# A change to a kernel

A Trainium2 kernel in Tile for eight cores. Each change is traced through the code before it is run; then its result is given, and at the end why.

## The inputs

From the reference program:

~~~python
kernel_name = 'mk_xattn_ffn_d1_seqx_r4_84ec20'
~~~

The reference program's inputs, by name, type and shape, before any split over the cores:

~~~text
x: bfloat16 [32, 112, 512]
ctx_2048: bfloat16 [32, 375, 512]
mask_BxSxS2_ff0: bfloat16 [32, 112, 375]
L0_xattn_wq: bfloat16 [512, 512]
L0_xattn_bq: bfloat16 [512]
L0_xattn_wk: bfloat16 [512, 512]
L0_xattn_bk: bfloat16 [512]
L0_xattn_wv: bfloat16 [512, 512]
L0_xattn_bv: bfloat16 [512]
L0_xattn_wo: bfloat16 [512, 512]
L0_xattn_bo: bfloat16 [512]
L0_ffn_gate_up_proj: bfloat16 [8, 704, 512]
L0_ffn_down_proj: bfloat16 [8, 512, 352]
L0_ffn_router_w: bfloat16 [8, 512]
~~~

## The kernel

This version passes the check below. Parts that the changes do not touch are left out, as marked.

~~~python
import contextlib
import numpy as np
from concourse import mybir
import concourse.bass as bass
from concourse.masks import make_identity
from concourse.libnrt import logical_to_physical_core_id, get_dma_mask_from_physical, PhysicalAddress
BF = mybir.dt.bfloat16
F16 = mybir.dt.float16
F32 = mybir.dt.float32
I32 = mybir.dt.int32
AF = mybir.ActivationFunctionType
OP = mybir.AluOpType
AX = mybir.AxisListType
ET = mybir.EngineType
NB, N, C, L, H, D = 4, 112, 512, 375, 16, 32
E, HID = 8, 352
LP = 384
LC = [128, 128, 119]
MAGIC = 1536.0
ISD = float(np.float32(1.0 / np.sqrt(D)))
SHIFT = 36.0
SUM_LO, SUM_HI = 1e-26, 1e35
MASK_HI, MASK_LO, MASK_OFF = 4.0, -80.0, -1000.0
FORCE_SLOW = False
def input_shard_spec():
    A = ("core_a", "core_b", "hbm")
    return {"x": (A, None, None), "ctx_2048": (A, None, None), "mask_BxSxS2_ff0": (A, None, None)}
def kernel(tc, ins, outs):
# ... lines 29 to 31 left out
    W = {k: ins["L0_xattn_" + k] for k in ("wq", "wk", "wv", "wo", "bq", "bk", "bv", "bo")}
    gup, dp, rw = ins["L0_ffn_gate_up_proj"], ins["L0_ffn_down_proj"], ins["L0_ffn_router_w"]
    outr = out.rearrange("(r b) n c -> r b n c", b=NB)
    pieces = [(0, 2), (2, 3), (3, 4)]
    gath = [nc.dram_tensor(f"gath{b0}", [8, b1 - b0, N, C], BF) for b0, b1 in pieces]
    with contextlib.ExitStack() as st:
        cst = st.enter_context(tc.sbuf_pool(name="cst", bufs=1))
        psM = st.enter_context(tc.psum_pool(name="psM", bufs=2))
        psT = st.enter_context(tc.psum_pool(name="psT", bufs=2))
        sb = st.enter_context(tc.sbuf_pool(name="att", bufs=1))
        gT = cst.tile([128, E, 4, 2 * HID], BF, name="gT")
        dT = cst.tile([128, E, 3, C], BF, name="dT")
        x1 = cst.tile([N, NB, C], F32, name="x1")
        hT = cst.tile([128, 4, NB * N], BF, name="hT")
        cwT = cst.tile([E, NB * N], BF, name="cwT")
        identb = cst.tile([128, 128], BF, name="identb")
        identh = cst.tile([128, 128], F16, name="identh")
        identf = cst.tile([128, 128], F32, name="identf")
        onesf = cst.tile([128, 128], F32, name="onesf")
        sp = contextlib.ExitStack()
        pr = sp.enter_context(tc.sbuf_pool(name="prep", bufs=1))
        xn = sb.tile([N, NB, C], BF, name="xn")
        ofa = sb.tile([128, NB * C], F32, name="ofa")
        wo_n = ofa[:, :2 * C].bitcast(BF).rearrange("p (j c) -> p j c", j=4)
        wo_q = ofa[:, 2 * C:].bitcast(F16).rearrange("p (j c) -> p j c", j=4)
        wn = {"wq": pr.tile([128, 4, C], BF, name="n_wq"), "wo": wo_n}
        wT = {k: sb.tile([128, 4, C], BF, name="T_" + k) for k in ("wk", "wv", "wo")}
        wT["wq"] = pr.tile([128, 4, C], BF, name="T_wq")
        cTs = sb.tile([128, NB, 4, LP], BF, name="cT")
        cT = [cTs[:, b] for b in range(NB)]
        cO = [0, 0, 0, LP - L]
        ctxf = ctx.rearrange("b l c -> (b l) c")
        mk = sb.tile([N, NB, LP], BF, name="mk")
        pb = pr.tile([128, 2, 4], BF, name="pb")
        bvb = sb.tile([128, C], BF, name="bvb")
        bob = sb.tile([128, C], BF, name="bob")
        rwn = sb.tile([E, C], BF, name="rwn")
        nc.gpsimd.memset(mk[:, :, L:], 0.0)
        make_identity(nc, identb[:])
        nc.sync.dma_start(out=xn[:], in_=x.rearrange("b n c -> n b c"))
        nc.scalar.dma_start(out=wn["wq"][:], in_=W["wq"].rearrange("(j p) c -> p j c", p=128))
        def load_ctx(b):
            nc.sync.dma_start_transpose(out=cT[b], in_=ctxf[b * L - cO[b]:b * L - cO[b] + LP])
        nc.sync.dma_start_transpose(out=wT["wk"][:], in_=W["wk"][:, :])
        load_ctx(0)
        nc.sync.dma_start_transpose(out=wT["wv"][:], in_=W["wv"][:, :])
        load_ctx(1)
        nc.sync.dma_start(out=wn["wo"], in_=W["wo"].rearrange("(j p) c -> p j c", p=128))
        nc.sync.dma_start(out=mk[:, :, :L], in_=mask.rearrange("b n l -> n b l"))
        load_ctx(2)
        load_ctx(3)
        for e in range(E):
            nc.sync.dma_start_transpose(out=gT[:, e], in_=gup[e])
            nc.sync.dma_start_transpose(out=dT[:, e, 0:2], in_=dp[e, :, 0:256])
            nc.sync.dma_start_transpose(out=dT[:, e, 2:3], in_=dp[e, :, 224:352])
        nc.gpsimd.dma_start(out=pb[:, 0], in_=W["bq"].rearrange("(j p) -> p j", p=128))
        nc.gpsimd.dma_start(out=pb[:, 1], in_=W["bk"].rearrange("(j p) -> p j", p=128))
        nc.gpsimd.dma_start(out=rwn[:], in_=rw[:, :])
        nc.gpsimd.dma_start(out=bob[:], in_=W["bo"][:].partition_broadcast(128))
        nc.gpsimd.dma_start(out=bvb[:], in_=W["bv"][:].partition_broadcast(128))
        nc.vector.tensor_copy(out=identh[:], in_=identb[:])
        nc.vector.tensor_copy(out=identf[:], in_=identb[:])
        nc.gpsimd.memset(onesf[:], 1.0)
        consts = cst.tile([128, 4], F32, name="consts")
        nc.gpsimd.memset(consts[:, 0:1], -SHIFT)
        nc.gpsimd.memset(consts[:, 1:2], -MAGIC)
        nc.gpsimd.memset(consts[:, 2:3], float(np.e))
        nc.gpsimd.memset(consts[:, 3:4], MAGIC)
        mhalf = cst.tile([128, 4], F32, name="mhalf")
        nc.gpsimd.memset(mhalf[:], -0.5)
        okone = cst.tile([128, 1], BF, name="okone")
        nc.gpsimd.memset(okone[:], 1.0)
        iot = cst.tile([128, E], F32, name="iot")
        for e in range(E):
            nc.gpsimd.memset(iot[:, e:e + 1], float(e))
        kT = sb.tile([128, NB, 4, LP], BF, name="kT")
        V = sb.tile([128, 3, NB * H, D + 1], BF, name="V")
        qT = sb.tile([128, NB, 4, N], BF, name="qT")
# ... lines 110 to 113 left out
        rsum = sb.tile([N, NB, H], F32, name="rsum")
        def quant_scales(pool, am, rows, ncol, tag):
            s = pool.tile([128, ncol], F32, name="s_" + tag)
            inv = pool.tile([128, ncol], F32, name="i_" + tag)
            nc.vector.tensor_scalar(out=s[:rows], in0=am, scalar1=1.0 / 127.0, scalar2=1e-8, op0=OP.mult, op1=OP.max)
            nc.vector.reciprocal(out=inv[:rows], in_=s[:rows])
            return s, inv
        T = dict(PE=0.0, ACT=0.0, DVE=0.0, POOL=0.0)
        R = {}
        taken = dict(mm=0, tr=0, S=0, gu=0)
        depth = dict(mm=2, tr=2, S=2, gu=3)
        streams = []
        HOP = 0.2
        def slot(kind):
            return f"{kind}.{taken[kind] % depth[kind]}"
        def take(kind):
            t = slot(kind)
            taken[kind] += 1
            R.pop(t, None)
            return t
        def use(eng, us, *made):
            T[eng] += us
            for t in made:
                R[t] = T[eng] + HOP
        def reset():
            top = max(T.values())
            for e in T:
                T[e] = top
            for kind in depth:
                for i in range(depth[kind]):
                    R[f"{kind}.{i}"] = 0.0
        def begins(want):
            eng, deps = want
            t = T[eng]
            for d in deps:
                d = d() if callable(d) else slot(d) if d in depth else d
                if d not in R:
                    return None
                t = max(t, R[d])
            return t
        def step(stream):
            eng, t = stream[1][0], begins(stream[1])
            T[eng] = t
            stream[1] = next(stream[2], None)
            if stream[1] is None:
                streams.remove(stream)
        def start(pri, task):
            want = next(task, None)
            if want is not None:
                streams.append([pri, want, task])
                streams.sort(key=lambda x: x[0])
        def run_all():
            while streams:
                able = [(begins(x[1]), x) for x in streams]
                able = [x for x in able if x[0] is not None]
                first = min(x[0] for x in able)
                step(next(x for t, x in able if t <= first + 0.25))
        def tick():
            again = True
            while again:
                again = False
                for x in list(streams):
                    t = begins(x[1])
                    if t is not None and t <= T["PE"] + 0.15:
                        step(x)
                        again = True
        def mm_tile():
            return psM.tile([128, C], F32, name="mm")
        def fold_max(src, rows, op1, op2, dst, tag):
            f1 = pr.tile([128, 4, 256], BF, name="f1")
            f2 = pr.tile([128, 4, 128], BF, name="f2")
            nc.vector.tensor_tensor(out=f1[:rows], in0=src[:rows, :, :256], in1=src[:rows, :, 256:], op=op1)
            nc.vector.tensor_tensor(out=f2[:rows], in0=f1[:rows, :, :128], in1=f1[:rows, :, 128:], op=op2)
            nc.vector.tensor_reduce(out=dst, in_=f2[:rows], axis=AX.X, op=op2)
        sw, inv_w, qh_w = {}, {}, {}
        def w_absmax(k):
            f = pr.tile([128, 4, C], BF, name="wf")
            nc.scalar.activation(out=f[:], in_=wn[k][:], func=AF.Abs)
            return f
        def w_scales(k, f):
            am = sb.tile([128, 4], F32, name="am_" + k)
            fold_max(f, 128, OP.max, OP.max, am[:], k)
            sw[k], inv_w[k] = quant_scales(sb, am[:], 128, 4, k)
        def w_quant(k, js, on_act=True):
            if k not in qh_w:
                qh_w[k] = pr.tile([128, 4, C], F16, name="qh")
            for j in js:
                if on_act:
                    nc.scalar.activation(out=qh_w[k][:, j], in_=wn[k][:, j], func=AF.Identity, bias=consts[:, 3:4], scale=inv_w[k][:, j:j + 1])
                else:
                    nc.vector.tensor_scalar(out=qh_w[k][:, j], in0=wn[k][:, j], scalar1=inv_w[k][:, j:j + 1], scalar2=MAGIC, op0=OP.mult, op1=OP.add)
        def w_transpose(k, ch):
            t = psT.tile([128, 2, C], F16, name="tr")
            for cj in range(2):
                for oj in range(4):
                    nc.tensor.transpose(t[:, cj, oj * 128:(oj + 1) * 128], qh_w[k][:, oj, (2 * ch + cj) * 128:(2 * ch + cj + 1) * 128], identh[:])
            nc.scalar.activation(out=wT[k][:, 2 * ch:2 * ch + 2], in_=t[:], func=AF.Identity, bias=consts[:, 1:2])
        def projK(b, o):
            p, t = mm_tile(), f"k{b}.{o}"
            free = take("mm")
            for k in range(4):
                nc.tensor.matmul(p[:, :L], lhsT=wT["wk"][:, k, o * 128:(o + 1) * 128], rhs=cT[b][:, k, cO[b]:cO[b] + L], start=(k == 0), stop=(k == 3))
            use("PE", 0.77, t)
            eng = "DVE" if b and T["DVE"] + 0.3 < T["ACT"] else "ACT"
            yield eng, [t]
            if eng == "DVE":
                nc.vector.tensor_scalar(out=kT[:, b, o, :L], in0=p[:, :L], scalar1=biasf[:, 1, o:o + 1], scalar2=None, op0=OP.add)
            else:
                nc.scalar.activation(out=kT[:, b, o, :L], in_=p[:, :L], func=AF.Identity, bias=biasf[:, 1, o:o + 1])
            use(eng, 0.5, free, f"K{b}.{o}")
        def projV(b, k):
            p, t = mm_tile(), f"v{b}.{k}"
            free = take("mm")
            for kk in range(4):
                nc.tensor.matmul(p[:LC[k]], lhsT=cT[b][:, kk, cO[b] + k * 128:cO[b] + k * 128 + LC[k]], rhs=wT["wv"][:, kk], start=(kk == 0), stop=(kk == 3))
            pv3 = p[:LC[k]].rearrange("p (h d) -> p h d", d=D)
            use("PE", 1.05, t)
            eng = "DVE" if T["DVE"] < T["ACT"] else "ACT"
            yield eng, [t]
            Vo = V[:LC[k], k, b * H:(b + 1) * H, :D]
            if eng == "DVE":
                nc.vector.tensor_copy(out=Vo, in_=pv3)
            else:
                nc.scalar.copy(out=Vo, in_=pv3)
            use(eng, 0.57, free, f"V{b}.{k}")
        ms = contextlib.ExitStack()
        ms.enter_context(tc.manual_schedule(engines={ET.PE, ET.Activation, ET.DVE, ET.Pool, ET.SP}))
        biasf = sb.tile([128, 2, 4], F32, name="biasf")
        nc.gpsimd.tensor_scalar(out=biasf[:, 1], in0=pb[:, 1], scalar1=1.0, scalar2=None, op0=OP.mult)
        nc.gpsimd.tensor_scalar(out=biasf[:, 0], in0=pb[:, 0], scalar1=ISD, scalar2=None, op0=OP.mult)
        wf = w_absmax("wq")
        st6 = pr.tile([N, NB, 6], F32, name="st6")
        mv = sb.tile([N, NB, 2], F32, name="mv")
        for b in range(NB):
            nc.vector.bn_stats(out=st6[:, b], in_=xn[:, b])
        for b in range(NB):
            nc.vector.bn_aggr(out=mv[:, b], in_=st6[:, b])
        rstd = pr.tile([N, NB], F32, name="rstd")
        nc.vector.tensor_scalar(out=rstd[:], in0=mv[:, :, 1], scalar1=1e-5, scalar2=None, op0=OP.add)
        nc.gpsimd.tensor_tensor(out=rstd[:], in0=rstd[:], in1=mhalf[:N], op=OP.pow)
        w_scales("wq", wf)
        mx = pr.tile([N, 2, NB], F32, name="mx")
        fold_max(xn, N, OP.max, OP.max, mx[:, 0], "a")
        fold_max(xn, N, OP.min, OP.min, mx[:, 1], "b")
        a2 = pr.tile([N, 2, NB], F32, name="a2")
        nc.vector.tensor_tensor(out=a2[:, 0], in0=mx[:, 0], in1=mv[:, :, 0], op=OP.subtract)
        nc.vector.tensor_tensor(out=a2[:, 1], in0=mv[:, :, 0], in1=mx[:, 1], op=OP.subtract)
        aa = pr.tile([N, NB], F32, name="aa")
        nc.vector.tensor_tensor(out=aa[:], in0=a2[:, 0], in1=a2[:, 1], op=OP.max)
        nc.vector.tensor_tensor(out=aa[:], in0=aa[:], in1=rstd[:], op=OP.mult)
        sx, ivx = quant_scales(sb, aa[:], N, NB, "x")
        nc.vector.tensor_tensor(out=ivx[:N], in0=ivx[:N], in1=rstd[:], op=OP.mult)
        qb = pr.tile([N, NB], F32, name="qb")
        nc.vector.tensor_tensor(out=qb[:], in0=ivx[:N], in1=mv[:, :, 0], op=OP.mult)
        nc.vector.tensor_scalar(out=qb[:], in0=qb[:], scalar1=-1.0, scalar2=MAGIC, op0=OP.mult, op1=OP.add)
        qx = pr.tile([N, NB, C], F16, name="qx")
        for b in range(NB):
            nc.vector.tensor_scalar(out=qx[:, b], in0=xn[:, b], scalar1=ivx[:N, b:b + 1], scalar2=qb[:, b:b + 1], op0=OP.mult, op1=OP.add)
        dg = pr.tile([N, NB, N], F32, name="dg")
        for b in range(NB):
            nc.gpsimd.tensor_scalar(out=dg[:, b], in0=identf[:N, :N], scalar1=sx[:N, b:b + 1], scalar2=ISD, op0=OP.mult, op1=OP.mult)
        w_quant("wq", (0, 1))
        list(projK(0, 0))
        list(projK(0, 1))
        w_quant("wq", (2, 3))
        list(projK(0, 2))
        list(projK(0, 3))
        w_transpose("wq", 0)
        w_transpose("wq", 1)
        xT = pr.tile([128, 4, NB * N], BF, name="xT")
        for half in range(2):
            t = psT.tile([128, 2, C], F16, name="tr")
            for jj in range(2):
                for b in range(NB):
                    nc.tensor.transpose(t[:, jj, b * N:(b + 1) * N], qx[:, b, (2 * half + jj) * 128:(2 * half + jj + 1) * 128], identh[:N, :N])
            if half == 0:
                nc.vector.tensor_scalar(out=xT[:, 0:2], in0=t[:, :, :NB * N], scalar1=-MAGIC, scalar2=None, op0=OP.add)
            else:
                nc.scalar.activation(out=xT[:, 2:4], in_=t[:, :, :NB * N], func=AF.Identity, bias=consts[:, 1:2])
        sxp = mm_tile()
        nc.tensor.matmul(sxp[:, :NB * N], lhsT=onesf[:N], rhs=dg[:].rearrange("p b n -> p (b n)"), start=True, stop=True)
        sxb = pr.tile([128, NB * N], F32, name="sxb")
        nc.vector.tensor_copy(out=sxb[:], in_=sxp[:, :NB * N])
        for o in range(4):
            p = mm_tile()
            for k in range(4):
                nc.tensor.matmul(p[:, :NB * N], lhsT=wT["wq"][:, k, o * 128:(o + 1) * 128], rhs=xT[:, k], start=(k == 0), stop=(k == 3))
            qf = pr.tile([128, NB * N], F32, name="qf", bufs=2)
            nc.vector.scalar_tensor_tensor(out=qf[:], in0=p[:, :NB * N], scalar=sw["wq"][:, o:o + 1], in1=sxb[:], op0=OP.mult, op1=OP.mult)
            nc.scalar.activation(out=qT[:, :, o], in_=qf[:].rearrange("p (b n) -> p b n", n=N), func=AF.Identity, bias=biasf[:, 0, o:o + 1])
        rwT = sb.tile([128, 4, E], BF, name="rwT")
        rwp = psT.tile([128, 2, C], BF, name="tr")
        for j in range(4):
            nc.tensor.transpose(rwp[:, 0, j * E:(j + 1) * E], rwn[:, j * 128:(j + 1) * 128], identb[:E, :E])
        nc.vector.tensor_copy(out=rwT[:], in_=rwp[:, 0, :4 * E].rearrange("p (j e) -> p j e", e=E))
        sp.close()
        wk3 = st.enter_context(tc.sbuf_pool(name="wk3", bufs=2, reuse_waits="tile"))
        swo = sb.tile([128, C], F32, name="swo")
        def prep_wo():
            am = sb.tile([128, 4], F32, name="am_wo")
            yield "DVE", ["wo"]
            for j in range(4):
                nc.vector.tensor_reduce(out=am[:, j:j + 1], in_=wn["wo"][:, j], axis=AX.X, op=OP.max, apply_absolute_value=True)
                use("DVE", 0.6)
                yield "DVE", []
            s, inv = quant_scales(sb, am[:], 128, 4, "wo")
            use("DVE", 0.5)
            for j in range(4):
                nc.vector.tensor_scalar(out=wo_q[:, j], in0=wn["wo"][:, j], scalar1=inv[:, j:j + 1], scalar2=MAGIC, op0=OP.mult, op1=OP.add)
            use("DVE", 0.9, "wo_q")
            dgo = wk3.tile([128, C], F32, name="yf", bufs=1)
            yield "POOL", ["wo_q"]
            for j in range(4):
                nc.gpsimd.tensor_scalar(out=dgo[:, j * 128:(j + 1) * 128], in0=identf[:], scalar1=s[:, j:j + 1], scalar2=None, op0=OP.mult)
            use("POOL", 2.3, "dgo")
            for ch in range(2):
                yield "PE", ["wo_q", "tr"]
                free = take("tr")
                t = psT.tile([128, 2, C], F16, name="tr")
                for cj in range(2):
# ... lines 334 to 351 left out
        def small(n, cols, dt=F32):
            return wk3.tile([N, cols], dt, name=n)
        def post(b, slow=False):
# ... lines 355 to 363 left out
            qo = wk3.tile([N, C], F16, name="qo")
# ... lines 365 to 368 left out
            t = psT.tile([128, 2, C], F16, name="tr")
# ... lines 370 to 374 left out
            oT = wk3.tile([128, 4, N], BF, name="oT")
# ... lines 376 to 387 left out
            yf = wk3.tile([128, C], F32, name="yf", bufs=1)
# ... lines 389 to 404 left out
            hb = wk3.tile([N, C], BF, name="hb")
# ... lines 406 to 409 left out
            t = psT.tile([128, 2, C], BF, name="tr")
# ... lines 411 to 445 left out
            t = psT.tile([128, 2, C], BF, name="tr")
# ... lines 447 to 451 left out
        def normalise(O, nh, sums, dst):
            rc = wk3.tile([N, 8], F32, name="rc")
            nc.vector.tensor_copy(out=sums, in_=O[:N, :, D])
            nc.vector.reciprocal(out=rc[:, :nh], in_=sums)
            nc.vector.tensor_tensor(out=dst.rearrange("p (h d) -> p h d", d=D), in0=O[:N, :, :D], in1=rc[:, :nh].unsqueeze(2).to_broadcast([N, nh, D]), op=OP.mult)
        def slow_attn(b, sl):
            with tc.For_i(0, 4) as g:
                qs = sl.tile([128, N], BF, name="qs")
                nc.vector.tensor_copy(out=qs[:], in_=qT[:, bass.ds(b, 1), bass.ds(g, 1), :])
                ks = sl.tile([128, LP], BF, name="ks")
                nc.vector.tensor_copy(out=ks[:], in_=kT[:, bass.ds(b, 1), bass.ds(g, 1), :])
                for j in range(4):
                    S = mm_tile()
                    nc.tensor.matmul(S[:N, :L], lhsT=qs[32 * j:32 * j + 32, :], rhs=ks[32 * j:32 * j + 32, :L], start=True, stop=True, tile_position=(32 * j, 0))
                    sm = sl.tile([N, L], F32, name="sm")
# ... lines 467 to 470 left out
                    pn = sl.tile([N, L], BF, name="pn")
                    nc.scalar.activation(out=pn[:], in_=sm[:], func=AF.Exp, bias=nm[:])
                    t = psT.tile([128, 2, C], BF, name="tr")
                    for k in range(3):
                        nc.tensor.transpose(t[:LC[k], 0, k * N:(k + 1) * N], pn[:, k * 128:k * 128 + LC[k]], identb[:N, :N])
                    pT = sl.tile([128, 3, N], BF, name="pT")
                    for k in range(3):
                        nc.vector.tensor_copy(out=pT[:LC[k], k], in_=t[:LC[k], 0, k * N:(k + 1) * N])
                    O = mm_tile()
# ... lines 480 to 484 left out
                    nc.vector.tensor_tensor(out=o, in0=o, in1=bvb[:N, bass.ds((g * 4 + j) * D, D)], op=OP.add)
        fb = st.enter_context(tc.sbuf_pool(name="ffn", bufs=2, reuse_waits="tile"))
        HO = [0, 128, 224]
        CH = 3 * E
        NP = CH // 2
        at = [fb.tile([128, CH, 128], BF, name="at0", bufs=1)[:], cTs[:, 2:4].rearrange("p b j l -> p (b j l)").rearrange("p (c n) -> p c n", n=128)]
        okv = at[0].rearrange("p c n -> p (c n)")
        okm = okv[:N, :NB * LP].rearrange("p (b l) -> p b l", b=NB)
        okt = okv[:N, NB * LP:(NB + 2) * LP].rearrange("p (b l) -> p b l", b=2)
        outt = wT["wk"][:N]
        cbs, Ys, hs = {}, {}, {}
        def weights(b, e):
            yield "PE", [f"cwT{b}", "mm"]
            free = take("mm")
            cp = mm_tile()
            for i in range(4):
                nc.tensor.matmul(cp[:, i * N:(i + 1) * N], lhsT=identb[:E, e + i:e + i + 1].to_broadcast([E, 128]), rhs=cwT[:, b * N:b * N + N], start=True, stop=True)
            use("PE", 0.23, f"cp{b}.{e}")
            yield "ACT", [f"cp{b}.{e}"]
            cb = fb.tile([128, 4 * N], BF, name="cb", bufs=4)
            nc.scalar.copy(out=cb[:], in_=cp[:, :4 * N])
            use("ACT", 0.43, free, f"cb{b}.{e}")
            for i in range(4):
                yield "DVE", [f"cb{b}.{e}"] + ([f"used{b - 1}.{e + i - 2}"] if b and e + i > 1 else [])
                h = fb.tile([128, 4, N], BF, name="hs", bufs=10)
                nc.vector.tensor_tensor(out=h[:], in0=hT[:, :, b * N:b * N + N], in1=cb[:, i * N:(i + 1) * N].unsqueeze(1).to_broadcast([128, 4, N]), op=OP.mult)
                hs[b, e + i] = h
                use("DVE", 0.3, f"hs{b}.{e + i}")
        last_exp = []
        late_psum = []
        def gu_kind():
            return slot("gu" if late_psum else "mm")
        def gate_up(b, i):
            es = sorted({2 * i // 3, (2 * i + 1) // 3})
            yield "PE", [gu_kind, f"hT{b}"] + (["at0"] if b == 0 else []) + [f"hs{b}.{e}" for e in es]
            if late_psum:
                free = take("gu")
                gu = late_psum[0].tile([128, 4 * 128], F32, name="gu", bufs=3)
            else:
                free = take("mm")
                gu = mm_tile()
            gu = gu[:].rearrange("p (s n) -> p s n", s=4)
            for s in range(4):
                e, j = divmod(2 * i + s % 2, 3)
                o = s // 2 * HID + HO[j]
                for k in range(4):
                    rhs = hs[b, e][:, k] if s > 1 else hT[:, k, b * N:b * N + N]
                    nc.tensor.matmul(gu[:, s, :N], lhsT=gT[:, e, k, o:o + 128], rhs=rhs, start=(k == 0), stop=(k == 3))
                use("PE", 0.23, f"gu{b}.{i}.{s}")
                if s == 1:
                    yield "PE", []
            for c in (2 * i, 2 * i + 1):
                if c % 3 == 2:
                    R[f"used{b}.{c // 3}"] = T["PE"]
            start(0, act(b, i, gu, free))
        def act(b, i, gu, free):
            yield "ACT", [f"gu{b}.{i}.1"]
            sg = fb.tile([128, 2, N], BF, name="sg", bufs=4)
            a = at[b % 2][:, 2 * i:2 * i + 2, :N]
            th = None
            if last_exp:
                nc.scalar.activation(out=sg[:], in_=gu[:, 0:2, :N], func=AF.Silu)
            else:
                th = fb.tile([128, 2, N], F32, name="th", bufs=1)
# ... lines 549 to 560 left out
        def slow_gate_up(e, sl):
# ... lines 562 to 565 left out
            cb = sl.tile([128, N], BF, name="scb")
            nc.scalar.copy(out=cb[:], in_=cp[:, :N])
            hse = sl.tile([128, 4, N], BF, name="shs")
            nc.vector.tensor_tensor(out=hse[:], in0=hT[:, :, :N], in1=cb[:].unsqueeze(1).to_broadcast([128, 4, N]), op=OP.mult)
            for j in range(3):
# ... lines 571 to 574 left out
                sg = sl.tile([128, N], BF, name="ssg")
                nc.scalar.activation(out=sg[:], in_=gu[:, :N], func=AF.Silu)
                nc.vector.tensor_tensor(out=at[0][:, bass.ds(e * 3 + j, 1), :N], in0=gu[:, 256:256 + N], in1=sg[:], op=OP.mult)
        def down(b, c):
            e, i = divmod(c, 3)
            if c == 0:
                Ys[b] = late_psum[0].tile([128, C], F32, name="Y", bufs=1)
            nc.tensor.matmul(Ys[b][:], lhsT=at[b % 2][:, c], rhs=dT[:, e, i], start=(c == 0), stop=(c == CH - 1))
            use("PE", 0.26)
            if c == CH - 1:
                nc.vector.tensor_tensor(out=outt[:, b], in0=Ys[b][:N], in1=x1[:, b], op=OP.add)
# ... lines 586 to 634 left out
        flags = sb.tile([1, 1], I32, name="flags")
        tmk = sb.tile([1, 1], F32, name="tmk")
        def check():
            yield "DVE", [f"of{b}.{h}" for b in range(NB) for h in range(2)]
            ok = wk3.tile([N, 2, NB, H], F32, name="ok", bufs=1)
# ... lines 640 to 648 left out
            tot = wk3.tile([1, 1], F32, name="tot", bufs=1)
            nc.vector.tensor_reduce(out=tot[:], in_=p[:1, :2 * NB * H], axis=AX.X, op=OP.add)
            good = float(N * NB * (LP + 2 * H))
            nc.vector.tensor_scalar(out=flags[:], in0=tot[:], scalar1=tmk[:], scalar2=good + (1.0 if FORCE_SLOW else 0.0), op0=OP.add, op1=OP.is_lt)
            use("DVE", 0.6, free)
        spP = contextlib.ExitStack()
        pp = spP.enter_context(tc.sbuf_pool(name="pp", bufs=1, reuse_waits="tile"))
        spS = contextlib.ExitStack()
        psS = spS.enter_context(tc.psum_pool(name="psS", bufs=2))
        Pt = [pp.tile([128, 3, H * N + 16], BF, name=f"P{i}") for i in range(2)]
        for i in range(2):
            nc.gpsimd.memset(Pt[i][:, :, H * N:], 0.0)
        ets, Ss = {}, {}
        def exp_mask(b, mt, free):
            yield "ACT", [f"mt{b}"]
            ets[b] = pp.tile([128, 3, N], BF, name="et", bufs=2)
            nc.scalar.activation(out=ets[b][:], in_=mt[:, 0, :3 * N].rearrange("p (k n) -> p k n", n=N), func=AF.Exp)
            use("ACT", 0.34, free, f"et{b}")
        def scores():
            for b in range(NB):
                yield "PE", ["tr", "mk"] + ([f"mul{b - 2}.{k}" for k in range(3)] if b > 1 else [])
                free = take("tr")
                mt = psT.tile([128, 2, C], BF, name="tr")
                for k in range(3):
                    nc.tensor.transpose(mt[:, 0, k * N:(k + 1) * N], mk[:, b, k * 128:(k + 1) * 128], identb[:N, :N])
                use("PE", 0.17, f"mt{b}")
                start(0, exp_mask(b, mt, free))
                for k in range(3):
                    for jh in range(2):
                        yield "PE", ["S", "qT"] + [f"K{b}.{o}" for o in range(4)]
                        free = take("S")
                        S = psS.tile([128, 2, C], F32, name="S")
                        for g in range(4):
                            for j in (2 * jh, 2 * jh + 1):
                                nc.tensor.matmul(S[:, j % 2, g * N:(g + 1) * N], lhsT=kT[32 * j:32 * j + 32, b, g, k * 128:(k + 1) * 128],
                                                 rhs=qT[32 * j:32 * j + 32, b, g], start=True, stop=True, tile_position=(32 * j, 0))
                        Ss[b, k, jh] = S, free
                        use("PE", 0.3, f"S{b}.{k}.{jh}")
        def exps():
            for b in range(NB):
                for k in range(3):
                    for jh in range(2):
                        yield "ACT", [f"S{b}.{k}.{jh}"] + ([f"pv{b - 2}.0", f"pv{b - 2}.1"] if b > 1 else [])
                        S, free = Ss[b, k, jh]
                        Pv = Pt[b % 2][:, k, :H * N].rearrange("p (g j n) -> p j g n", j=4, n=N)
                        nc.scalar.activation(out=Pv[:, 2 * jh:2 * jh + 2], in_=S[:, :, :4 * N].rearrange("p j (g n) -> p j g n", n=N), func=AF.Exp, bias=consts[:, 0:1])
                        use("ACT", 0.89, free, f"P{b}.{k}.{jh}")
            last_exp.append(True)
            spS.close()
            late_psum.append(st.enter_context(tc.psum_pool(name="psF", bufs=2)))
        def mask_mult(ks, eng, step, us):
            for b in range(NB):
                for k in ks:
                    for h in range(0, H, step):
                        yield eng, [f"P{b}.{k}.0", f"P{b}.{k}.1", f"et{b}"]
                        pk = Pt[b % 2][:LC[k], k, h * N:(h + step) * N].rearrange("p (h n) -> p h n", n=N)
                        (nc.gpsimd if eng == "POOL" else nc.vector).tensor_tensor(out=pk, in0=pk, in1=ets[b][:LC[k], k:k + 1, :].to_broadcast([LC[k], step, N]), op=OP.mult)
                        use(eng, us, *([f"mul{b}.{k}"] if h + step == H else []))
        def norm(b, hh, O, free):
            yield "DVE", [f"pv{b}.{hh}"]
            normalise(O[:, :8 * (D + 1)].rearrange("p (h d) -> p h d", d=D + 1), 8, rsum[:, b, hh * 8:hh * 8 + 8], ofa[:N, b * C + hh * 256:b * C + (hh + 1) * 256])
            use("DVE", 0.75, free, f"on{b}.{hh}")
            yield "POOL", [f"on{b}.{hh}"]
            o = ofa[:N, b * C + hh * 256:b * C + (hh + 1) * 256]
            nc.gpsimd.tensor_tensor(out=o, in0=o, in1=bvb[:N, hh * 256:(hh + 1) * 256], op=OP.add)
            use("POOL", 0.57, f"of{b}.{hh}")
        def pv():
            for b in range(NB):
                P = Pt[b % 2]
                for hh in range(2):
                    yield "PE", ["mm"] + [f"mul{b}.{k}" for k in range(3)] + [f"V{b}.{k}" for k in range(3)] + ["wo_q" if b < 2 else "wo_done"]
                    free = take("mm")
                    O = mm_tile()
                    for h8 in range(8):
                        h = hh * 8 + h8
                        for k in range(3):
                            nc.tensor.matmul(O[:, h8 * (D + 1):(h8 + 1) * (D + 1)], lhsT=P[:LC[k], k, h * N:h * N + 128], rhs=V[:LC[k], k, b * H + h], start=(k == 0), stop=(k == 2))
                    use("PE", 0.66, f"pv{b}.{hh}")
                    start(0, norm(b, hh, O, free))
        def project():
            for v in range(NB):
                for f, b, i in [(projV, v, i) for i in range(3)] + [(projK, v + 1, i) for i in range(4) if v + 1 < NB]:
                    yield "PE", ["mm", f"c{b}", "wv"]
                    start(0, f(b, i))
        def pairs():
            for i in range(NP):
                yield from gate_up(0, i)
        def clear_dT():
            for e in range(E):
                yield "POOL", ["dT"]
                nc.gpsimd.memset(dT[0:32, e, 2], 0.0)
                use("POOL", 0.46)
        def then(*tasks):
            for t in tasks:
                yield from t
        reset()
        base = T["PE"]
        for t, at_us in dict(wo=0.0, mk=0.0, wv=1.5, c0=0.0, c1=1.0, c2=6.0, c3=8.0, dT=40.0).items():
            R[t] = base + at_us
        T["ACT"] = base + 1.25
        T["DVE"] = base + 0.65
        R["qT"] = T["ACT"] + HOP
        R["mm.0"] = R["mm.1"] = base + 0.6
        start(2, exps())
        start(1, scores())
        start(3, mask_mult((0,), "POOL", 4, 1.0))
        start(4, mask_mult((1, 2), "DVE", H, 1.0))
        start(1, pv())
        start(1, then(post(0), weights(0, 0), weights(0, 4)))
# ... lines 758 to 763 left out
        start(6, pairs())
        run_all()
        behind = nc.gpsimd.memset(cst.tile([1, 1], F32, name="mark")[:], 0.0)
        ms.close()
        for p in range(len(pieces)):
            tc.hold_ready_signals([list(range(8))], behind.ins, stream=f"piece{p}")
        ms.enter_context(tc.manual_schedule(engines={ET.PE, ET.Activation, ET.DVE, ET.Pool, ET.SP}))
        spP.close()
        flag = nc.values_load(flags[:], engines=[ET.PE, ET.Activation, ET.DVE, ET.Pool, ET.SP], min_val=0, max_val=1)
        with tc.If(flag > 0):
            with tc.sbuf_pool(name="slow", bufs=2) as sl:
                with tc.For_i(0, NB) as bi:
                    slow_attn(bi, sl)
                with tc.For_i(0, 2) as bi:
                    for _ in post(bi, slow=True):
                        pass
                with tc.For_i(0, E) as ei:
                    slow_gate_up(ei, sl)
        nc.gpsimd.memset(at[1][:, :, N:], 0.0)
        nc.scalar.activation(out=cst.tile([1, 1], F32, name="table")[:], in_=consts[:1, 0:1], func=AF.Silu)
# ... lines 784 to 819 left out
~~~

## The check

Each version is built for the chip and then run in the instruction-level simulator with its race detector on. The run must end, and the outputs must be finite and agree with the reference within bounds. A version can fail by a data race, a semaphore race, a deadlock, NaN or inf, wrong values, a read of memory that it has not written, or a refusal by the build. The simulator fills memory that was never written with NaN and refuses most reads of bytes that still belong to an earlier tile. Tile gives a tile its slot at its first write; tiles of one tag take their slots in the order in which the code first writes them, while other ready work may be reordered; a deadlock over slots is found when the kernel is built. The race detector takes semaphore waits and drains, with what follows from them, as order. Queue order serves between TensorE's matmuls and transposes, except in the row-tile case below; on another engine it does not order a compute instruction's write after an earlier compute instruction's read, whatever the distance. It also counts as data races, when nothing orders them, two engines on one PSUM bank and 32-partition quadrant, reads included; two matmuls from different row tiles of one tiling mode into one bank and quadrant; and two Pool instructions in which different Q7 cores both read or both write the same 16 partitions, the cores being counted from each operand's start partition. A wait on an engine's compute instruction covers its earlier compute instructions. Most reads of SBUF or PSUM bytes last written under another tensor's name are refused, padding included.

## Change 1, to the kernel above

~~~diff
--- before.py
+++ after.py
@@ -56,7 +56,13 @@
         wo_q = ofa[:, 2 * C:].bitcast(F16).rearrange("p (j c) -> p j c", j=4)
         wn = {"wq": pr.tile([128, 4, C], BF, name="n_wq"), "wo": wo_n}
         wT = {k: sb.tile([128, 4, C], BF, name="T_" + k) for k in ("wk", "wv", "wo")}
-        wT["wq"] = pr.tile([128, 4, C], BF, name="T_wq")
+        room = gT[:, 5:8].rearrange("p e k n -> p (e k n)")
+        wT["wq"] = room[:, :2048].rearrange("p (k c) -> p k c", k=4)
+        qx = room[:N, 2048:4096].bitcast(F16).rearrange("p (b c) -> p b c", b=NB)
+        xT = room[:, 4096:5888].rearrange("p (k m) -> p k m", k=4)
+        sxb = room[:, 5888:6784].bitcast(F32)
+        dg = room[:N, 6784:7680].bitcast(F32).rearrange("p (b n) -> p b n", b=NB)
+        qf = room[:, 7680:8576 - 128].bitcast(F32)
         cTs = sb.tile([128, NB, 4, LP], BF, name="cT")
         cT = [cTs[:, b] for b in range(NB)]
         cO = [0, 0, 0, LP - L]
@@ -80,10 +86,12 @@
         nc.sync.dma_start(out=mk[:, :, :L], in_=mask.rearrange("b n l -> n b l"))
         load_ctx(2)
         load_ctx(3)
-        for e in range(E):
-            nc.sync.dma_start_transpose(out=gT[:, e], in_=gup[e])
-            nc.sync.dma_start_transpose(out=dT[:, e, 0:2], in_=dp[e, :, 0:256])
-            nc.sync.dma_start_transpose(out=dT[:, e, 2:3], in_=dp[e, :, 224:352])
+        def load_experts(es):
+            for e in es:
+                nc.sync.dma_start_transpose(out=gT[:, e], in_=gup[e])
+                nc.sync.dma_start_transpose(out=dT[:, e, 0:2], in_=dp[e, :, 0:256])
+                nc.sync.dma_start_transpose(out=dT[:, e, 2:3], in_=dp[e, :, 224:352])
+        load_experts(range(5))
         nc.gpsimd.dma_start(out=pb[:, 0], in_=W["bq"].rearrange("(j p) -> p j", p=128))
         nc.gpsimd.dma_start(out=pb[:, 1], in_=W["bk"].rearrange("(j p) -> p j", p=128))
         nc.gpsimd.dma_start(out=rwn[:], in_=rw[:, :])
@@ -118,7 +126,7 @@
             nc.vector.tensor_scalar(out=s[:rows], in0=am, scalar1=1.0 / 127.0, scalar2=1e-8, op0=OP.mult, op1=OP.max)
             nc.vector.reciprocal(out=inv[:rows], in_=s[:rows])
             return s, inv
-        T = dict(PE=0.0, ACT=0.0, DVE=0.0, POOL=0.0)
+        T = dict(PE=0.0, ACT=0.0, DVE=0.0, POOL=0.0, SP=0.0)
         R = {}
         taken = dict(mm=0, tr=0, S=0, gu=0)
         depth = dict(mm=2, tr=2, S=2, gu=3)
@@ -180,8 +188,9 @@
         def mm_tile():
             return psM.tile([128, C], F32, name="mm")
         def fold_max(src, rows, op1, op2, dst, tag):
-            f1 = pr.tile([128, 4, 256], BF, name="f1")
-            f2 = pr.tile([128, 4, 128], BF, name="f2")
+            nb = src.shape[1]
+            f1 = pr.tile([128, 4, 256], BF, name="f1")[:, :nb]
+            f2 = pr.tile([128, 4, 128], BF, name="f2")[:, :nb]
             nc.vector.tensor_tensor(out=f1[:rows], in0=src[:rows, :, :256], in1=src[:rows, :, 256:], op=op1)
             nc.vector.tensor_tensor(out=f2[:rows], in0=f1[:rows, :, :128], in1=f1[:rows, :, 128:], op=op2)
             nc.vector.tensor_reduce(out=dst, in_=f2[:rows], axis=AX.X, op=op2)
@@ -244,63 +253,91 @@
         wf = w_absmax("wq")
         st6 = pr.tile([N, NB, 6], F32, name="st6")
         mv = sb.tile([N, NB, 2], F32, name="mv")
-        for b in range(NB):
-            nc.vector.bn_stats(out=st6[:, b], in_=xn[:, b])
-        for b in range(NB):
-            nc.vector.bn_aggr(out=mv[:, b], in_=st6[:, b])
-        rstd = pr.tile([N, NB], F32, name="rstd")
-        nc.vector.tensor_scalar(out=rstd[:], in0=mv[:, :, 1], scalar1=1e-5, scalar2=None, op0=OP.add)
-        nc.gpsimd.tensor_tensor(out=rstd[:], in0=rstd[:], in1=mhalf[:N], op=OP.pow)
+        rstd = sb.tile([N, NB], F32, name="rstd")
+        mx = pr.tile([N, 2, NB], F32, name="mx")
+        a2 = pr.tile([N, 2, NB], F32, name="a2")
+        aa = sb.tile([N, NB], F32, name="aa")
+        qb = sb.tile([N, NB], F32, name="qb")
+        def x_stats(b0, b1):
+            for b in range(b0, b1):
+                nc.vector.bn_stats(out=st6[:, b], in_=xn[:, b])
+            for b in range(b0, b1):
+                nc.vector.bn_aggr(out=mv[:, b], in_=st6[:, b])
+            r = rstd[:, b0:b1]
+            nc.vector.tensor_scalar(out=r, in0=mv[:, b0:b1, 1], scalar1=1e-5, scalar2=None, op0=OP.add)
+            nc.gpsimd.tensor_tensor(out=r, in0=r, in1=mhalf[:N, :b1 - b0], op=OP.pow)
+            fold_max(xn[:, b0:b1], N, OP.max, OP.max, mx[:, 0, b0:b1], "a")
+            fold_max(xn[:, b0:b1], N, OP.min, OP.min, mx[:, 1, b0:b1], "b")
+            nc.vector.tensor_tensor(out=a2[:, 0, b0:b1], in0=mx[:, 0, b0:b1], in1=mv[:, b0:b1, 0], op=OP.subtract)
+            nc.vector.tensor_tensor(out=a2[:, 1, b0:b1], in0=mv[:, b0:b1, 0], in1=mx[:, 1, b0:b1], op=OP.subtract)
+            nc.vector.tensor_tensor(out=aa[:, b0:b1], in0=a2[:, 0, b0:b1], in1=a2[:, 1, b0:b1], op=OP.max)
+            nc.vector.tensor_tensor(out=aa[:, b0:b1], in0=aa[:, b0:b1], in1=r, op=OP.mult)
+        def x_quant(b0, b1):
+            sx, ivx = quant_scales(sb, aa[:, b0:b1], N, b1 - b0, f"x{b0}")
+            nc.vector.tensor_tensor(out=ivx[:N], in0=ivx[:N], in1=rstd[:, b0:b1], op=OP.mult)
+            q = qb[:, b0:b1]
+            nc.vector.tensor_tensor(out=q, in0=ivx[:N], in1=mv[:, b0:b1, 0], op=OP.mult)
+            nc.vector.tensor_scalar(out=q, in0=q, scalar1=-1.0, scalar2=MAGIC, op0=OP.mult, op1=OP.add)
+            for b in range(b0, b1):
+                nc.vector.tensor_scalar(out=qx[:, b], in0=xn[:, b], scalar1=ivx[:N, b - b0:b - b0 + 1], scalar2=qb[:, b:b + 1], op0=OP.mult, op1=OP.add)
+                nc.gpsimd.tensor_scalar(out=dg[:, b], in0=identf[:N, :N], scalar1=sx[:N, b - b0:b - b0 + 1], scalar2=ISD, op0=OP.mult, op1=OP.mult)
+        def queries(b0, b1):
+            n0, n = b0 * N, (b1 - b0) * N
+            for half in range(2):
+                yield "PE", ["tr", f"qx{b0}"]
+                free = take("tr")
+                t = psT.tile([128, 2, C], F16, name="tr")
+                for jj in range(2):
+                    for b in range(b0, b1):
+                        nc.tensor.transpose(t[:, jj, (b - b0) * N:(b - b0 + 1) * N], qx[:, b, (2 * half + jj) * 128:(2 * half + jj + 1) * 128], identh[:N, :N])
+                use("PE", 0.12 * (b1 - b0), f"xt{b0}")
+                yield "ACT", [f"xt{b0}"]
+                nc.scalar.activation(out=xT[:, 2 * half:2 * half + 2, n0:n0 + n], in_=t[:, :, :n], func=AF.Identity, bias=consts[:, 1:2])
+                use("ACT", 0.1 + 2 * n * 0.00083, free, f"xT{b0}")
+            yield "PE", ["mm", f"qx{b0}"]
+            free = take("mm")
+            p = mm_tile()
+            nc.tensor.matmul(p[:, :n], lhsT=onesf[:N], rhs=dg[:, b0:b1].rearrange("p b n -> p (b n)"), start=True, stop=True)
+            use("PE", 0.0021 * n, f"sxp{b0}")
+            yield "ACT", [f"sxp{b0}"]
+            nc.scalar.copy(out=sxb[:, n0:n0 + n], in_=p[:, :n])
+            use("ACT", 0.1 + n * 0.00083, free, f"sx{b0}")
+            for o in range(4):
+                yield "PE", ["mm", f"xT{b0}", "wqT"]
+                free = take("mm")
+                p = mm_tile()
+                for k in range(4):
+                    nc.tensor.matmul(p[:, :n], lhsT=wT["wq"][:, k, o * 128:(o + 1) * 128], rhs=xT[:, k, n0:n0 + n], start=(k == 0), stop=(k == 3))
+                use("PE", 0.002 * n + 0.03, f"qp{b0}.{o}")
+                start(0, bias_q(b0, b1, o, p, free))
+        def bias_q(b0, b1, o, p, free):
+            n0, n = b0 * N, (b1 - b0) * N
+            yield "DVE", [f"qp{b0}.{o}", f"sx{b0}"]
+            f = qf[:, :n] if b0 else qf[:, o % 2 * N:o % 2 * N + N]
+            nc.vector.scalar_tensor_tensor(out=f, in0=p[:, :n], scalar=sw["wq"][:, o:o + 1], in1=sxb[:, n0:n0 + n], op0=OP.mult, op1=OP.mult)
+            use("DVE", 0.1 + n * 0.00105, free)
+            T["ACT"] = max(T["ACT"], T["DVE"] + HOP)
+            nc.scalar.activation(out=qT[:, b0:b1, o], in_=f.rearrange("p (b n) -> p b n", n=N), func=AF.Identity, bias=biasf[:, 0, o:o + 1])
+            use("ACT", 0.1 + n * 0.00083, f"Q{b0}.{o}")
+        def prepared():
+            x_quant(1, NB)
+            use("DVE", 2.6, "qx1")
+        x_stats(0, 1)
+        x_quant(0, 1)
         w_scales("wq", wf)
-        mx = pr.tile([N, 2, NB], F32, name="mx")
-        fold_max(xn, N, OP.max, OP.max, mx[:, 0], "a")
-        fold_max(xn, N, OP.min, OP.min, mx[:, 1], "b")
-        a2 = pr.tile([N, 2, NB], F32, name="a2")
-        nc.vector.tensor_tensor(out=a2[:, 0], in0=mx[:, 0], in1=mv[:, :, 0], op=OP.subtract)
-        nc.vector.tensor_tensor(out=a2[:, 1], in0=mv[:, :, 0], in1=mx[:, 1], op=OP.subtract)
-        aa = pr.tile([N, NB], F32, name="aa")
-        nc.vector.tensor_tensor(out=aa[:], in0=a2[:, 0], in1=a2[:, 1], op=OP.max)
-        nc.vector.tensor_tensor(out=aa[:], in0=aa[:], in1=rstd[:], op=OP.mult)
-        sx, ivx = quant_scales(sb, aa[:], N, NB, "x")
-        nc.vector.tensor_tensor(out=ivx[:N], in0=ivx[:N], in1=rstd[:], op=OP.mult)
-        qb = pr.tile([N, NB], F32, name="qb")
-        nc.vector.tensor_tensor(out=qb[:], in0=ivx[:N], in1=mv[:, :, 0], op=OP.mult)
-        nc.vector.tensor_scalar(out=qb[:], in0=qb[:], scalar1=-1.0, scalar2=MAGIC, op0=OP.mult, op1=OP.add)
-        qx = pr.tile([N, NB, C], F16, name="qx")
-        for b in range(NB):
-            nc.vector.tensor_scalar(out=qx[:, b], in0=xn[:, b], scalar1=ivx[:N, b:b + 1], scalar2=qb[:, b:b + 1], op0=OP.mult, op1=OP.add)
-        dg = pr.tile([N, NB, N], F32, name="dg")
-        for b in range(NB):
-            nc.gpsimd.tensor_scalar(out=dg[:, b], in0=identf[:N, :N], scalar1=sx[:N, b:b + 1], scalar2=ISD, op0=OP.mult, op1=OP.mult)
+        x_stats(1, NB)
         w_quant("wq", (0, 1))
         list(projK(0, 0))
         list(projK(0, 1))
         w_quant("wq", (2, 3))
+        w_transpose("wq", 0)
+        w_transpose("wq", 1)
         list(projK(0, 2))
         list(projK(0, 3))
-        w_transpose("wq", 0)
-        w_transpose("wq", 1)
-        xT = pr.tile([128, 4, NB * N], BF, name="xT")
-        for half in range(2):
-            t = psT.tile([128, 2, C], F16, name="tr")
-            for jj in range(2):
-                for b in range(NB):
-                    nc.tensor.transpose(t[:, jj, b * N:(b + 1) * N], qx[:, b, (2 * half + jj) * 128:(2 * half + jj + 1) * 128], identh[:N, :N])
-            if half == 0:
-                nc.vector.tensor_scalar(out=xT[:, 0:2], in0=t[:, :, :NB * N], scalar1=-MAGIC, scalar2=None, op0=OP.add)
-            else:
-                nc.scalar.activation(out=xT[:, 2:4], in_=t[:, :, :NB * N], func=AF.Identity, bias=consts[:, 1:2])
-        sxp = mm_tile()
-        nc.tensor.matmul(sxp[:, :NB * N], lhsT=onesf[:N], rhs=dg[:].rearrange("p b n -> p (b n)"), start=True, stop=True)
-        sxb = pr.tile([128, NB * N], F32, name="sxb")
-        nc.vector.tensor_copy(out=sxb[:], in_=sxp[:, :NB * N])
-        for o in range(4):
-            p = mm_tile()
-            for k in range(4):
-                nc.tensor.matmul(p[:, :NB * N], lhsT=wT["wq"][:, k, o * 128:(o + 1) * 128], rhs=xT[:, k], start=(k == 0), stop=(k == 3))
-            qf = pr.tile([128, NB * N], F32, name="qf", bufs=2)
-            nc.vector.scalar_tensor_tensor(out=qf[:], in0=p[:, :NB * N], scalar=sw["wq"][:, o:o + 1], in1=sxb[:], op0=OP.mult, op1=OP.mult)
-            nc.scalar.activation(out=qT[:, :, o], in_=qf[:].rearrange("p (b n) -> p b n", n=N), func=AF.Identity, bias=biasf[:, 0, o:o + 1])
+        reset()
+        R["qx0"] = R["wqT"] = 0.0
+        start(0, queries(0, 1))
+        run_all()
         rwT = sb.tile([128, 4, E], BF, name="rwT")
         rwp = psT.tile([128, 2, C], BF, name="tr")
         for j in range(4):
@@ -516,7 +553,7 @@
             return slot("gu" if late_psum else "mm")
         def gate_up(b, i):
             es = sorted({2 * i // 3, (2 * i + 1) // 3})
-            yield "PE", [gu_kind, f"hT{b}"] + (["at0"] if b == 0 else []) + [f"hs{b}.{e}" for e in es]
+            yield "PE", [gu_kind, f"hT{b}"] + (["at0", "loads"] if b == 0 else []) + [f"hs{b}.{e}" for e in es]
             if late_psum:
                 free = take("gu")
                 gu = late_psum[0].tile([128, 4 * 128], F32, name="gu", bufs=3)
@@ -675,7 +712,7 @@
                 start(0, exp_mask(b, mt, free))
                 for k in range(3):
                     for jh in range(2):
-                        yield "PE", ["S", "qT"] + [f"K{b}.{o}" for o in range(4)]
+                        yield "PE", ["S"] + [f"Q{min(b, 1)}.{o}" for o in range(4)] + [f"K{b}.{o}" for o in range(4)]
                         free = take("S")
                         S = psS.tile([128, 2, C], F32, name="S")
                         for g in range(4):
@@ -733,9 +770,13 @@
         def pairs():
             for i in range(NP):
                 yield from gate_up(0, i)
+        def load_last():
+            yield "SP", [f"Q1.{o}" for o in range(4)]
+            load_experts(range(5, E))
+            use("SP", 0.1, "loads")
         def clear_dT():
             for e in range(E):
-                yield "POOL", ["dT"]
+                yield "POOL", ["dT", "loads"]
                 nc.gpsimd.memset(dT[0:32, e, 2], 0.0)
                 use("POOL", 0.46)
         def then(*tasks):
@@ -745,10 +786,9 @@
         base = T["PE"]
         for t, at_us in dict(wo=0.0, mk=0.0, wv=1.5, c0=0.0, c1=1.0, c2=6.0, c3=8.0, dT=40.0).items():
             R[t] = base + at_us
-        T["ACT"] = base + 1.25
-        T["DVE"] = base + 0.65
-        R["qT"] = T["ACT"] + HOP
-        R["mm.0"] = R["mm.1"] = base + 0.6
+        prepared()
+        start(2, queries(1, NB))
+        start(2, load_last())
         start(2, exps())
         start(1, scores())
         start(3, mask_mult((0,), "POOL", 4, 1.0))
~~~

### Trace

1. The diff, hunk by hunk.
 - `room` aliases `gT[:, 5:8]` and carries `wT["wq"]`, `qx`, `xT`, `sxb`, `dg`, `qf`.
 - Expert loads split: 0..4 early, 5..7 in `load_last`.
 - `T` gains `SP`.
 - `fold_max` slices `f1`, `f2` to `nb` blocks.
 - Query preparation becomes `x_stats`, `x_quant`, `queries`, `bias_q`, `prepared`; batch 0 runs first, batches 1..3 run inside the streams. Tags `tr` and `mm` are used through `take`.
 - `gate_up` and `clear_dT` wait for `loads`; `scores` waits for `Q…` instead of `qT`.
 - The start of the main schedule drops the `qT`, `T` and `mm` seeds and starts two streams.

2. Sizes of the views. One expert of `gT` is 4*704 = 2816 elements, so `room` has 8448. `wq` takes 2048 (4*512), `qx` 2048 (F16, 4*512), `xT` 1792 (4*448), `sxb` 896 (448 fp32), `dg` 896 (4*112 fp32). `qf` is 7680:8448, 768 elements, 384 fp32. For `b0=0` it uses at most 224, for `b0=1` 336. Every view fits and none overlaps. All fp32 starts are even bf16 offsets (5888, 6784, 7680), so they are 4-byte aligned inside the row, since 5*2816 is even too.

3. Are bytes read under another name, or unwritten? Every view belongs to tile `gT`, as `wo_n` and `wo_q` belong to `ofa`. `wq` is written whole by both `w_transpose` calls before `queries`. `qx` and `dg` are written for rows :112, and the transposes read `qx[:, b, ...]` on those rows; the `sxp` matmul contracts `onesf[:N]` with `dg[:, b0:b1]` on 112 rows. `xT` halves 0 and 1 cover all four k blocks before the `o` loop. `sxb` columns n0..n0+n are written before `bias_q` reads them. No unwritten byte is read.

4. `sp.close()` ends `pr`, yet `prepared()` runs later. Does it touch a dead tile? `x_quant` reads `aa`, `rstd`, `qb`, `mv`, `xn` (all `sb`), `identf` (`cst`), scales allocated from `sb`, and views of `gT`. `mx`, `a2`, `st6`, `f1`, `f2` stay in `pr`, but are used only in `x_stats` and, for `f1` and `f2`, in `w_scales`, all calls of which precede the close. `qh` and `wf` also finish before it. `bias_q` uses `sw["wq"]` and `biasf`, both `sb`. The moves of `rstd`, `aa`, `qb` to `sb` close this.

5. Shapes. `x_stats(1, 4)`: `mv[:, 1:4, 1]` and `r` are [112,3], `mhalf[:N, :3]` matches, `f1[:, :3]` takes [112,3,256], the reduce gives [112,3] into `mx[:, 0, 1:4]`. For the weight, `src.shape[1]` is 4, as before. In `x_quant(1, 4)` the scale has 3 columns, indexed `b - b0` = 0..2, while `qb` is indexed by `b`; both match their writes. `qT[:, b0:b1, o]` is [128,3,112] against `f` of 336. The batch-0 case is [128,1,112] against 112.

6. PSUM. Transposes for `b0=1` put 336 F16 columns in each of two rows of `t`, 2 KiB in all, with even runs of 112 starting on 4-byte boundaries, the layout in which the Trainium skill's PSUM page says 2-byte transposes land at their own addresses. `p[:, :336]` is one bank. Readers are ACT and DVE; GpSimd touches only SBUF. `scalar_tensor_tensor` has one PSUM input and one SBUF tensor input, legal for VectorE. Banks: psM 2, psT 2, psS 4, total 8, unchanged.

7. Is any stream left without its key? First run: `reset()` gives `mm.*` and `tr.*`; `qx0` and `wqT` are set. Trip half 0: `take("tr")` removes a slot, ACT puts it back; half 1 the same. `sxp` takes `mm` and ACT frees it. For o = 0 to 3, each takes `mm` and starts `bias_q`, which frees it on DVE and sets `Q0.o`. The run drains. Main run: `prepared` sets `qx1`, `wqT` is still in `R`, and `queries(1, 4)` sets `Q1.0..3`. `load_last` needs those and sets `loads`. `scores` at b=0 needs `Q0`, at b=1, 2, 3 needs `Q1`. No visible stream still asks for `qT`.

8. Can slots deadlock? Each `take` requires the previous owner's freeing instruction to be emitted already, so each engine's order waits only on earlier-emitted work. Untracked tiles (`w_transpose`, `rwp`) are evacuated by instructions emitted before the next tracked use. `queries(1, 4)` competes with `scores` for `tr`, but `exp_mask` needs only `mt` to free its slot, and with `project`, whose `projV`/`projK` free theirs. The `bias_q` ACT instruction is emitted right after its DVE producer. No cycle appears.

9. Late loads over `room`. Can the DMA overwrite `wq`, `qx` or `qf` under a reader? The python order is fixed by `yield "SP", [f"Q1.{o}" ...]`: the last `bias_q` of the second set is emitted first, and all transposes, `sxp` and projection matmuls come before it in their stream. Batch 0 finished in the first `run_all`. Hence every reader precedes the DMA in program order and Tile generates the WAR waits from overlap on `gT`. Between `b0=1` trips, `qf[:, :n]` is reused by DVE after ACT reads it; that is a tracked WAR as well.

10. Are readers of experts 5..7 emitted after the loads? `gate_up(0, i)` names `loads` even for i=0, so i=7 (e=4,5) and i=11 (e=7) follow as well. `clear_dT` waits for `loads`, so zeroing `dT[0:32, e, 2]` cannot be overwritten by a later load. `down` uses `late_psum`, and its batch-0 inputs come from `gate_up`. Slow-path reads come after `run_all`.

11. Transposes now run later. All are issued from SP, one stream, so the two-stream corruption of the Trainium skill's DMA page does not arise; against this core's own remote-DMA sends Tile serialises them, and `hold_ready_signals` stays behind `behind`. The left-out gather lines cannot be judged.

12. Pool and DVE order at the front. Pool: `biasf`, pow for batch 0, `dg` 0, pow for 1..3, then `dg` 1..3. DVE: `x_stats(0, 1)` waits for the first pow, `x_quant(0, 1)`, `w_scales`, `x_stats(1, NB)`. No wait points forward. All Pool operands start at partition 0, so core shares agree.

13. Space. `pr` shrinks by roughly 18 KiB; `sb` gains a few [P, ≤4] fp32 tiles, small growth. The total cannot be formed, as parts are left out.

14. Numerics. Per-row scales depend on each batch only, so splitting 0 and 1..3 changes no value. `xT` half 0 moves from DVE `add -MAGIC` to ACT `Identity` with bias `consts[:, 1:2]` = -MAGIC, the same sum.

15. Weighing. No fault was found in the printed lines. The riskiest access is the DMA of experts 5..7 over the query scratch, closed by `yield "SP", [f"Q1.{o}" for o in range(4)]` together with Tile's tracking on `gT`, and on the reading side by `"loads"` in `gate_up` and `clear_dT`. The expectation is a pass; residual doubt lies in space and unseen lines.

Verdict before the run: it passes the check (chance of passing: 77 in 100).

### Result

The version passed the check.

## Why change 1 passed

A near version produced NaN or inf:

~~~text
concourse.bass_interp.WorkerFailure: Worker process crashed during simulation: 1 (exit code 1), 2 (exit code 1), 3 (exit code 1), 4 (exit code 1), 5 (exit code 1), 6 (exit code 1), 7 (exit code 1), 8 (exit code 1)
Worker 1 raised bass_rust.NonfiniteError: unnamed has 176 nonfinite elements, 1.2276785714285714%
(The other workers' errors are in this exception's `raised`, and on stderr.)
~~~

From that version to this one:

~~~diff
--- before.py
+++ after.py
@@ -87,8 +87,10 @@
         load_ctx(2)
         load_ctx(3)
-        for e in range(E):
-            nc.sync.dma_start_transpose(out=gT[:, e], in_=gup[e])
-            nc.sync.dma_start_transpose(out=dT[:, e, 0:2], in_=dp[e, :, 0:256])
-            nc.sync.dma_start_transpose(out=dT[:, e, 2:3], in_=dp[e, :, 224:352])
+        def load_experts(es):
+            for e in es:
+                nc.sync.dma_start_transpose(out=gT[:, e], in_=gup[e])
+                nc.sync.dma_start_transpose(out=dT[:, e, 0:2], in_=dp[e, :, 0:256])
+                nc.sync.dma_start_transpose(out=dT[:, e, 2:3], in_=dp[e, :, 224:352])
+        load_experts(range(5))
         nc.gpsimd.dma_start(out=pb[:, 0], in_=W["bq"].rearrange("(j p) -> p j", p=128))
         nc.gpsimd.dma_start(out=pb[:, 1], in_=W["bk"].rearrange("(j p) -> p j", p=128))
@@ -125,5 +127,5 @@
             nc.vector.reciprocal(out=inv[:rows], in_=s[:rows])
             return s, inv
-        T = dict(PE=0.0, ACT=0.0, DVE=0.0, POOL=0.0)
+        T = dict(PE=0.0, ACT=0.0, DVE=0.0, POOL=0.0, SP=0.0)
         R = {}
         taken = dict(mm=0, tr=0, S=0, gu=0)
@@ -552,5 +554,5 @@
         def gate_up(b, i):
             es = sorted({2 * i // 3, (2 * i + 1) // 3})
-            yield "PE", [gu_kind, f"hT{b}"] + (["at0"] if b == 0 else []) + [f"hs{b}.{e}" for e in es]
+            yield "PE", [gu_kind, f"hT{b}"] + (["at0", "loads"] if b == 0 else []) + [f"hs{b}.{e}" for e in es]
             if late_psum:
                 free = take("gu")
@@ -769,7 +771,11 @@
             for i in range(NP):
                 yield from gate_up(0, i)
+        def load_last():
+            yield "SP", [f"Q1.{o}" for o in range(4)]
+            load_experts(range(5, E))
+            use("SP", 0.1, "loads")
         def clear_dT():
             for e in range(E):
-                yield "POOL", ["dT"]
+                yield "POOL", ["dT", "loads"]
                 nc.gpsimd.memset(dT[0:32, e, 2], 0.0)
                 use("POOL", 0.46)
@@ -783,4 +789,5 @@
         prepared()
         start(2, queries(1, NB))
+        start(2, load_last())
         start(2, exps())
         start(1, scores())
~~~

`room = gT[:, 5:8]...` lends the bytes of experts 5 to 7 to the query scratch, so this holds only if those weights are fetched after the last scratch use and before their first read. `load_last` does the first: it yields until every `Q1.o` exists, and so comes after every query matmul and `bias_q` in program order. Tile then orders the overlapping accesses on `gT`. `"loads"` in `gate_up` does the second.

The near version issued `for e in range(E)` at the top. The weights of experts 5 to 7 came first, the scratch writes then replaced most of them, and nothing fetched them again. `gate_up` for those experts would multiply by leftover query scratch, part of it F16 and fp32 bit patterns read as bf16. The order was legal, so there was no race, only wrong contents.

The message names neither instruction nor tile. 176 is 1.2276785714 % of 14336 = 128 × 112, the size of one `gu[:, s, :N]` product, so `gate_up` is the likely place. The size alone does not prove it, since other [128, 112] results exist.

The rule comes from the code: dependency tracking keeps program order and does not restore overwritten data. On a chip the near version would compute with the same spoiled weights (not run).

The trace in hindsight. Steps 9 and 10 decided it: the late load sits behind all `Q1.o`, and the readers of experts 5 to 7 sit behind `loads`. These are the lines that the near version lacked. The pass settles for the simulator the doubts of step 13 on space, where the total could not be formed, and of step 11 on the left-out gather lines. Step 7's remark on `qT` covered visible streams only, which the finished build also settles.

To carry over. When scratch is laid over a buffer that a load fills, and is used before the loaded data is read, check that the load is issued after the last scratch access and before the first real read, because tracked dependencies keep the written order, even one that leaves scratch in place of the data.
